# Spreading the clearing of the sum buffers over the lookup phase, and splitting the load and store semaphores of the first normalisation phase

A Trainium2 kernel in raw Bass, reviewed for correctness before it was run.

## The reference

~~~python
import numpy as np
import jax
import jax.numpy as jnp
def _softmax(x, axis=-1):
    return jax.nn.softmax(x, axis=axis)
def _gelu(x):
    return jax.nn.gelu(x, approximate=True)
def _silu(x):
    return jax.nn.silu(x)
def _sigmoid(x):
    return jax.nn.sigmoid(x)
def _layernorm(x, axis=-1, eps=1e-05):
    m = jnp.mean(x, axis=axis, keepdims=True)
    v = jnp.var(x, axis=axis, keepdims=True)
    return (x - m) / jnp.sqrt(v + eps)
def _scatter_add(tgt, idx, src, axis=0):
    return tgt.at[idx].add(src)
def _segment_sum(src, seg, n):
    return jax.ops.segment_sum(src, seg, n)
kernel_name = 'mk_gnn_resnorm_d2_gnn_r8_fb1a2a'
def setup_inputs(seed: int=0):
    np.random.seed(seed)
    _w = jnp.asarray
    def _rec_inputs():
        import jax
        import jax.numpy as jnp
        _gk = jax.random.key(seed)
        x = -0.000202 + 1 * jax.random.normal(jax.random.fold_in(_gk, 1), (12500, 128), jnp.float32)
        src = jax.random.randint(jax.random.fold_in(_gk, 2), (400000,), 0, 12500, jnp.int32)
        dst = jax.random.randint(jax.random.fold_in(_gk, 3), (400000,), 0, 12500, jnp.int32)
        _o = jnp.argsort(dst, stable=True)
        src = src[_o]
        dst = dst[_o]
        edge_attr_64 = -5.16925e-05 + 1.00005 * jax.random.normal(jax.random.fold_in(_gk, 11), (400000, 64), jnp.float32)
        return (x, src, dst, edge_attr_64)
    x, src, dst, edge_attr_64 = _rec_inputs()
    def _L0_gnn_setup():
        import jax, jax.numpy as jnp
        import numpy as np
        N_NODES = 6250
        key = jax.random.key(seed)
        k1, k2, k3, k4 = jax.random.split(key, 4)
        N, E, D_IN, D_OUT = (N_NODES, 200000, 128, 128)
        x = jax.random.normal(k1, (N, D_IN), dtype=jnp.float32)
        edge_index = jax.random.randint(k2, (2, E), 0, N, dtype=jnp.int64)
        W = jax.random.normal(k3, (D_IN, D_OUT), dtype=jnp.float32) * (1.0 / np.sqrt(D_IN))
        b = jax.random.normal(k4, (D_OUT,), dtype=jnp.float32) * 0.01
        return {'x': x, 'edge_index': edge_index, 'W': W, 'b': b}
    _L0_gnn_all = _L0_gnn_setup()
    _L0_gnn_in = {k: v for k, v in _L0_gnn_all.items() if k in ('W', 'b')}
    del _L0_gnn_all
    def _L1_gnn_setup():
        import jax, jax.numpy as jnp
        import numpy as np
        NEG_SLOPE = 0.2
        key = jax.random.key(seed)
        ks = jax.random.split(key, 10)
        N, E, D, ED = (12500, 200000, 128, 64)
        x = jax.random.normal(ks[0], (N, D), dtype=jnp.float32)
        edge_index = jax.random.randint(ks[1], (2, E), 0, N, dtype=jnp.int32)
        edge_attr = jax.random.normal(ks[2], (E, ED), dtype=jnp.float32)
        s = 1.0 / np.sqrt(D)
        W = jax.random.normal(ks[3], (D, D), dtype=jnp.float32) * s
        att_src = jax.random.normal(ks[4], (D,), dtype=jnp.float32) * s
        att_dst = jax.random.normal(ks[5], (D,), dtype=jnp.float32) * s
        bias = jnp.zeros((D,), dtype=jnp.float32)
        We = jax.random.normal(ks[6], (ED, D), dtype=jnp.float32) / np.sqrt(ED)
        be = jnp.zeros((D,), dtype=jnp.float32)
        return {'x': x, 'edge_index': edge_index, 'edge_attr': edge_attr, 'W': W, 'att_src': att_src, 'att_dst': att_dst, 'bias': bias, 'We': We, 'be': be}
    _L1_gnn_all = _L1_gnn_setup()
    _L1_gnn_in = {k: v for k, v in _L1_gnn_all.items() if k in ('W', 'att_src', 'att_dst', 'bias', 'We', 'be')}
    del _L1_gnn_all
    return {'x': x, 'src': src, 'dst': dst, 'edge_attr_64': edge_attr_64, 'L0_gnn_W': _L0_gnn_in['W'], 'L0_gnn_b': _L0_gnn_in['b'], 'L1_gnn_W': _L1_gnn_in['W'], 'L1_gnn_att_src': _L1_gnn_in['att_src'], 'L1_gnn_att_dst': _L1_gnn_in['att_dst'], 'L1_gnn_bias': _L1_gnn_in['bias'], 'L1_gnn_We': _L1_gnn_in['We'], 'L1_gnn_be': _L1_gnn_in['be']}
def reference(x, src, dst, edge_attr_64, L0_gnn_W, L0_gnn_b, L1_gnn_W, L1_gnn_att_src, L1_gnn_att_dst, L1_gnn_bias, L1_gnn_We, L1_gnn_be):
    import jax
    import jax.numpy as jnp
    def _L0_gnn_ref(x, edge_index, W, b):
        import jax, jax.numpy as jnp
        import numpy as np
        N_NODES = 6250
        N = x.shape[0]
        loops = jnp.arange(N, dtype=edge_index.dtype)
        row = jnp.concatenate([edge_index[0], loops])
        col = jnp.concatenate([edge_index[1], loops])
        deg = jax.ops.segment_sum(jnp.ones_like(col, dtype=x.dtype), col, num_segments=N)
        deg_inv_sqrt = jnp.where(deg > 0, jax.lax.rsqrt(jnp.maximum(deg, 1.0)), 0.0)
        norm = deg_inv_sqrt[row] * deg_inv_sqrt[col]
        xl = x @ W + b
        msg = norm[:, None] * xl[col]
        out = jax.ops.segment_sum(msg, row, num_segments=N)
        return out
    def _L1_gnn_ref(x, edge_index, edge_attr, W, att_src, att_dst, bias, We, be):
        import jax, jax.numpy as jnp
        import numpy as np
        NEG_SLOPE = 0.2
        N = x.shape[0]
        edge_feat = edge_attr @ We + be
        h = x @ W
        loop = jnp.arange(N, dtype=edge_index.dtype)
        src = jnp.concatenate([edge_index[0], loop])
        dst = jnp.concatenate([edge_index[1], loop])
        a_s = h @ att_src
        a_d = h @ att_dst
        e = jax.nn.leaky_relu(a_s[src] + a_d[dst], NEG_SLOPE)
        seg_max = jax.ops.segment_max(e, dst, num_segments=N)
        e = jnp.exp(e - seg_max[dst])
        denom = jax.ops.segment_sum(e, dst, num_segments=N)
        alpha = e / (denom[dst] + 1e-16)
        out = jax.ops.segment_sum(h[src] * alpha[:, None], dst, num_segments=N)
        return out + bias
    edge_index = jnp.stack([src, dst])
    x = _layernorm(x + _L0_gnn_ref(x, edge_index, L0_gnn_W, L0_gnn_b), axis=-1)
    x = _layernorm(x + _L1_gnn_ref(x, edge_index, edge_attr_64, L1_gnn_W, L1_gnn_att_src, L1_gnn_att_dst, L1_gnn_bias, L1_gnn_We, L1_gnn_be), axis=-1)
    return x
_drawn_inputs = setup_inputs
def setup_inputs(seed=0):
    import zlib
    import numpy as np
    out = dict(_drawn_inputs(seed))
    spreads = {'L1_gnn_bias': (0.0, 0.1), 'L1_gnn_be': (0.0, 0.1)}
    factors = {'L0_gnn_b': 3.97}
    for name, (base, spread) in spreads.items():
        noise = np.random.default_rng([zlib.crc32(name.encode()), seed]).standard_normal(out[name].shape)
        drawn = base * np.exp(spread * noise) if base else spread * noise
        out[name] = jnp.asarray(drawn.astype(out[name].dtype))
    for name, factor in factors.items():
        out[name] = (out[name] * factor).astype(out[name].dtype)
    return out
~~~

## The kernel before

This version passed the check below.

Parts that the change does not touch are left out, as marked.

~~~python
from contextlib import ExitStack
import concourse.bass as bass
from concourse import mybir
F32 = mybir.dt.float32
BF16 = mybir.dt.bfloat16
I32 = mybir.dt.int32
ALU = mybir.AluOpType
ACT = mybir.ActivationFunctionType
AX_X = mybir.AxisListType.X
P = 128
CHUNKS = 2
GE = CHUNKS * P
U = 8
COPIES = 4
STEP = 4
MASKED = 1e36
SLOPE = 0.2
EPS = 1e-5
TINY = 2.0 ** -12
HT = 4
HB = 4
HX = P + 2
def cdiv(a, b):
    return -(-a // b)
def after(eng, sem, count):
    if isinstance(count, int) and count <= 0:
        return
    eng.wait_ge(sem, count)
def ticks(eng, total, unroll, lag, emit, begin=None):
# ... lines 30 to 32 left out
    with eng.Fori(1, whole) as i:
        loaded = [begin(i)] if begin else []
        for u in range(unroll):
            emit(i, u, *loaded)
# ... lines 37 to 40 left out
def live(i, u, unroll, lag, total):
    return not isinstance(i, int) or 0 <= unroll * i + u - lag < total
def build(nc, x, src, dst, w0, b0, w1, att_src, att_dst, bias, out):
    N, D = x.shape
    E = src.shape[0]
    ET = E // P
    CH = max(c for c in range(1, P + 1) if ET % c == 0)
    RP = ET // CH
    RPP = cdiv(RP, HT) * HT
    NB = cdiv(N, P)
    STEPS = cdiv(NB + 1, STEP)
    NC = STEPS * STEP
    NP = NC * P
    G = E // GE + NB
    G = cdiv(G, U) * U
    assert COPIES == 2 * CHUNKS and CHUNKS == 2 and U % 4 == 0
    EP = E + GE
    TAIL = N - (STEPS - 1) * STEP * P
    BO = 2
    assert D == P and E % P == 0 and NB < P and 0 < TAIL < STEP * P
    edges = nc.dram_tensor("edges", (2, EP, 2), BF16, kind="Internal").ap()
    sums = [nc.dram_tensor(f"sums{k}", (NP + P, D), F32, kind="Internal").ap() for k in range(COPIES)]
    hx = nc.dram_tensor("hx", (NP, HX), F32, kind="Internal").ap()
    x1_dram = nc.dram_tensor("x1_dram", (NP, D), F32, kind="Internal").ap()
    def step_rows(t, s):
        return t[bass.ds(s * (STEP * P), STEP * P), :].rearrange("(q p) f -> p q f", p=P)
    def block_of(eng, g):
# ... lines 68 to 72 left out
    with ExitStack() as ctx:
        def sb(name, shape, dt=F32, to=ctx):
            return to.enter_context(nc.sbuf_tensor(name, shape, dt))
        def psum(name, shape, dt=F32, to=ctx):
            return to.enter_context(nc.psum_tensor(name, shape, dt))
        def sem(name):
            return ctx.enter_context(nc.semaphore(name))
        def sems(name, n):
            return [sem(f"{name}{k}") for k in range(n)]
        iota_row = sb("iota_row", [P, P])
# ... lines 83 to 94 left out
        node3 = sb("node3", [P, NC, 3])
        s_load = sems("s_load_", 2)
        s_iota = sem("s_iota")
        s_const = sem("s_const")
        s_cast = sem("s_cast")
        s_edges_out = sem("s_edges_out")
        s_zero = sem("s_zero")
        s_zero_out = sem("s_zero_out")
        s_bits = sem("s_bits")
        s_split = sem("s_split")
# ... lines 105 to 111 left out
        s_which = sem("s_which")
        s_found = sems("s_found_", 2)
        s_asfloat = sem("s_asfloat")
        s_less = sem("s_less")
        s_within = sem("s_within")
        s_lower = sem("s_lower")
        s_diff = sem("s_diff")
        s_hist = sem("s_hist")
        BATCHES = RPP // HT
        with ExitStack() as ph:
# ... lines 122 to 133 left out
            node = sb("node", [P, NC], F32, ph)
            row = sb("row", [P, 2, NC], F32, ph)
            which = sb("which", [P, 2, STEP], I32, ph)
            found = sb("found", [P, 2, STEP, CH], I32, ph)
            values = sb("values", [P, 2, STEP, CH], F32, ph)
            less = sb("less", [P, 2, STEP, CH], F32, ph)
            within = sb("within", [P, NC], F32, ph)
            lower = sb("lower", [P, NC + 1], F32, ph)
            part2 = sb("part2", [P, 2], F32, ph)
            diff = sb("diff", [P, 2, P], F32, ph)
            next_is = sb("next_is", [P, P], F32, ph)
            earlier = sb("earlier", [P, P], F32, ph)
            int_row = sb("int_row", [P, P], I32, ph)
            int_part = sb("int_part", [P, 1], I32, ph)
            int_base = sb("int_base", [P, NC], I32, ph)
            zeros = sb("zeros", [P, 25 * D], F32, ph)
            ps_hist = psum("ps_hist", [P, NB], F32, ph)
            ps_total = psum("ps_total", [P, P], F32, ph)
            ps_below = psum("ps_below", [P, NC], F32, ph)
            ps_deg = psum("ps_deg", [P, NC], F32, ph)
            with nc.Block() as block:
                @block.sync
                def _(sp):
                    sp.dma_start(dst_i[:, :], dst.rearrange("(p t) -> p t", p=P)).then_inc(s_load[0], 16)
                    sp.dma_start(src_i[:, :], src.rearrange("(p t) -> p t", p=P)).then_inc(s_load[1], 16)
                    sp.wait_ge(s_zero, 1)
                    rows = NP + P
                    chunk = 25 * P
                    n = 0
                    for k in range(COPIES):
                        for r in range(0, rows, chunk):
                            m = min(chunk, rows - r)
                            sp.dma_start(sums[k][r:r + m, :].rearrange("(p a) f -> p (a f)", p=P),
                                         zeros[:, 0:m // P * D]).then_inc(s_zero_out, 16)
                            n += 1
                    sp.wait_ge(s_cast, 8)
                    for k in range(2):
                        sp.dma_start(edges[k, 0:E, :].rearrange("(p t) c -> p (t c)", p=P),
                                     parts[:, k, :, :].rearrange("p t c -> p (t c)")).then_inc(s_edges_out, 16)
                        sp.dma_start(edges[k, E:EP, :].rearrange("(o t) c -> o (t c)", o=1),
                                     pad_parts[:, k, :, :].rearrange("p t c -> p (t c)")).then_inc(s_edges_out, 16)
                    sp.wait_ge(s_edges_out, 64)
                    sp.wait_ge(s_zero_out, 16 * n)
                @block.scalar
                def _(act):
                    def choose(i, u):
                        s = 2 * i + u
                        if isinstance(i, int) and s == 0:
                            act.wait_ge(s_find, 1)
                        if not isinstance(i, int) or i >= 1:
                            act.wait_ge(s_found[u], 16 * STEP * i)
                        act.nop(nofuse=True)
                        nc.scalar.copy(which[:, u, :], row[:, 0, bass.ds(s * STEP, STEP)]).then_inc(s_which, 1)
                    ticks(act, STEPS, 2, 0, choose)
                @block.gpsimd
                def _(pool):
                    nc.gpsimd.iota(int_row[:, :], [[1, P]], base=0, channel_multiplier=0).then_inc(s_iota, 1)
                    nc.gpsimd.iota(int_part[:, :], [[0, 1]], base=0, channel_multiplier=1).then_inc(s_iota, 1)
                    nc.gpsimd.iota(int_base[:, :], [[P, NC]], base=0, channel_multiplier=0).then_inc(s_iota, 1)
                    nc.gpsimd.memset(zeros[:, :], 0.0).then_inc(s_zero, 1)
                    dst_rows = dst.rearrange("(k c) -> k c", c=CH)
                    def find(i, u):
                        s = 2 * i + u
                        pool.wait_ge(s_which, s + 1)
                        after(pool, s_asfloat, s - 1)
                        pool.nop(nofuse=True)
                        for q in range(STEP):
                            pool.indirect_dma_start(
                                found[:, u, q, :], None, dst_rows,
                                bass.IndirectOffsetOnAxis(which[:, u, q:q + 1], 0)).then_inc(s_found[u], 16)
                    ticks(pool, STEPS, 2, 0, find)
                @block.vector
                def _(dve):
# ... lines 207 to 213 left out
                    dve.wait_ge(s_const, 6)
                    nc.vector.tensor_scalar(trash[:, :], iota_part[:, :], float(NP), None, ALU.add).then_inc(s_const, 1)
                    for tile, op in ((ident, ALU.is_equal), (earlier, ALU.is_lt), (upto, ALU.is_ge)):
                        nc.vector.tensor_scalar(tile[:, :], iota_row[:, :], iota_part[:, 0:1], None, op).then_inc(s_const, 1)
# ... lines 218 to 264 left out
                    nc.vector.memset(pad_parts[:, 1, :, 0], float(N % P)).then_inc(s_cast, 1)
                    nc.vector.memset(pad_parts[:, 0, :, 1], float(2 * NP)).then_inc(s_cast, 1)
                    nc.vector.memset(pad_parts[:, 1, :, 1], 0.0).then_inc(s_cast, 1)
                    def count(i, u):
                        s = 2 * i + u
                        if live(i, u, 2, 0, STEPS):
# ... lines 271 to 278 left out
                            nc.vector.tensor_reduce(within[:, bass.ds(s * STEP, STEP)], less[:, u, :, :],
                                                    op=ALU.add, axis=mybir.AxisListType.X).then_inc(s_within, 1)
                    ticks(dve, STEPS, 2, 0, count)
                    nc.vector.memset(lower[:, NC:NC + 1], float(E)).then_inc(s_lower, 1)
                    dve.wait_ge(s_find, 2)
                    dve.wait_ge(s_within, STEPS)
                    nc.vector.tensor_tensor(lower[:, 0:NC], row[:, 1, :], within[:, :], ALU.add).then_inc(s_lower, 1)
                    nc.vector.tensor_scalar(part2[:, 0:1], iota_part[:, :], 1.0, None, ALU.subtract).then_inc(s_diff, 1)
# ... lines 287 to 297 left out
                def _(pe):
                    for b in range(BATCHES):
                        pe.wait_ge(s_onehot, b + 1)
                        for j in range(HT):
                            last = nc.tensor.matmul(
                                ps_hist[:, :], onehots[:, b, 0:P, j], onehots[:, b, P:P + NB, j],
                                start=(b == 0 and j == 0), stop=(b == BATCHES - 1 and j == HT - 1))
                        last.then_inc(s_counted, 1)
                    pe.wait_ge(s_heads, 1)
# ... lines 307 to 313 left out
                    pe.matmul(ps_deg[:, :], diff[:, 1, :], lower[:, 1:NC + 1], start=False, stop=True).then_inc(s_hist, 1)
        s_w = sems("s_w_", 4)
        s_x = sems("s_x_", 2)
        s_xpad = sem("s_xpad")
        s_xt = sem("s_xt")
# ... lines 319 to 332 left out
        GW = 512
        GPARTS = cdiv(G, GW)
# ... lines 335 to 338 left out
        with ExitStack() as ph:
# ... lines 340 to 355 left out
            with nc.Block() as block:
                @block.gpsimd
                def _(pool):
                    nc.gpsimd.iota(gi[:, :], [[1, G]], base=0, channel_multiplier=0).then_inc(s_giota, 1)
                @block.sync
                def _(sp):
# ... lines 362 to 364 left out
                    def load(i, u):
                        s = 2 * i + u
                        after(sp, s_xt, s - 1)
                        if isinstance(i, int) and s == STEPS - 1:
                            sp.wait_ge(s_xpad, 1)
                            q = TAIL // P
                            if q:
                                sp.dma_start(xs[:, u, 0:q, :], x[N - TAIL:N - TAIL + q * P, :].rearrange(
                                    "(q p) f -> p q f", p=P)).then_inc(s_x[u], 16)
                            sp.dma_start(xs[0:TAIL - q * P, u, q, :], x[N - TAIL + q * P:N, :]).then_inc(s_x[u], 16)
                        else:
                            sp.dma_start(xs[:, u, :, :], step_rows(x, s)).then_inc(s_x[u], 16)
                    ticks(sp, STEPS, 2, 0, load)
                @block.tensor
                def _(pe):
# ... lines 380 to 390 left out
                    def step(i, u):
                        s = 2 * i + u
                        if live(i, u, 2, 0, STEPS):
                            last = isinstance(i, int) and s == STEPS - 1
                            pe.wait_ge(s_x[u], 16 * (i + 1) + (16 if last and TAIL // P else 0))
                            after(pe, s_xtc, s - 1)
                            for q in range(STEP):
# ... lines 398 to 421 left out
                def _(dve):
# ... lines 423 to 455 left out
                    nc.vector.tensor_scalar(group_edge[0:1, :], edge_base[0:1, :], float(E), None,
                                            ALU.min).then_inc(s_tabc, 1)
                    dve.wait_ge(s_sqrt, 1)
                    nc.vector.reciprocal(dis[:, :], root[:, :]).then_inc(s_dis, 1)
# ... lines 460 to 473 left out
                    LAST = STEPS - 1
# ... lines 475 to 497 left out
        def copy_of(u, j):
            return (CHUNKS * u + j) % COPIES
        with ExitStack() as ph:
            rows = sb("rows", [2, U, GE, 2], BF16, ph)
            ones_bf = sb("ones_bf", [2, P], BF16, ph)
            cols = sb("cols", [P, U, 2 * CHUNKS], F32, ph)
# ... lines 504 to 514 left out
            with nc.Block() as block:
                @block.sync
                def _(sp):
                    def load(i, u):
                        g = U * i + u
                        first = sp.value_load(group_edge[0:1, bass.ds(g, 1)], min_val=0, max_val=E)
                        after(sp, s_bc, g - U + 1)
                        sp.dma_start(rows[:, u, :, :].rearrange("o e c -> o (e c)"),
                                     edges[:, bass.ds(first, GE), :].rearrange("o e c -> o (e c)")
                                     ).then_inc(s_row[u], 16)
                    ticks(sp, G, U, 0, load)
                @block.tensor
                def _(pe):
                    pe.wait_ge(s_ones, 1)
                    LB = 2
                    def tick(i, u, blocks=None):
                        t = U * i + u
                        if live(i, u, U, 0, G):
# ... lines 533 to 535 left out
                            for c in range(2):
                                for j in range(CHUNKS):
                                    k = GE + CHUNKS * c + j
                                    pe.matmul(ps[:, k:k + 1], rows[:, u, j * P:(j + 1) * P, c], ones_bf[:, 0:1],
                                              start=True, stop=True)
                            pe.matmul(ps[:, 0:GE], ones_bf[:, :], rows[:, u, :, 0], start=True,
                                      stop=True).then_inc(s_bc, 1)
                        if live(i, u, U, 1, G):
# ... lines 544 to 550 left out
                        if live(i, u, U, LB, G):
                            v = u % 2
                            b = blocks[u] if blocks else block_of(pe, t - LB)
                            after(pe, s_msgc, t - 3)
                            pe.wait_ge(s_mixc, t - 1)
# ... lines 556 to 561 left out
                def _(dve):
                    nc.vector.memset(edge_tab[:, 4 * G:4 * (G + U)], 0.0)
                    nc.vector.memset(ones_bf[:, :], 1.0).then_inc(s_ones, 1)
                    def tick(i, u, blocks=None):
# ... lines 566 to 575 left out
                        if here:
                            b = blocks[BO + u] if blocks else block_of(dve, t)
                            if u % 4 == 0:
                                after(dve, s_saved, 2 * i + u // 4 - 1)
# ... lines 580 to 629 left out
                @block.gpsimd
                def _(pool):
                    def tick(i, u):
                        t = U * i + u
                        pool.wait_ge(s_idx, t + 1)
                        pool.wait_ge(s_msgc, t + 1)
                        for j in range(CHUNKS):
                            after(pool, s_scat[(u - 2) % 4][j], 16 * uses(i, u, 2, 4))
                            pool.nop(nofuse=True)
                            pool.indirect_dma_start(
                                sums[copy_of(u, j)], bass.IndirectOffsetOnAxis(idx[:, u % 4, j:j + 1], 0),
                                msg[:, u % 4, j, :], None, compute_op=ALU.add).then_inc(s_scat[u % 4][j], 16)
                    ticks(pool, G, U, 0, tick)
                    for v in range(4):
                        for j in range(CHUNKS):
                            pool.wait_ge(s_scat[v][j], 16 * (G // 4))
        s_in = sems("s_in_", 2)
        s_wl = sems("s_wl_", 3)
        s_wt = sem("s_wt")
        s_wtc = sem("s_wtc")
        s_wa = sem("s_wa")
        s_wcat = sem("s_wcat")
        s_sum = sem("s_sum")
        s_res = sem("s_res")
        s_st = sem("s_st")
        s_ag = sem("s_ag")
        s_rt = sem("s_rt")
        s_ri = sem("s_ri")
        s_x1n = sem("s_x1n")
        s_x1t = sem("s_x1t")
        s_x1tc = sem("s_x1tc")
        s_h = sem("s_h")
        s_hxc = sem("s_hxc")
        s_node = sem("s_node")
        s_hx1 = sem("s_hx1")
        s_out1 = sems("s_out1", 2)
        s_pad0 = sem("s_pad0")
        with ExitStack() as ph:
            w1_sb = sb("w1_sb", [P, D], F32, ph)
            w1t = sb("w1t", [P, D], F32, ph)
            att = sb("att", [P, 2], F32, ph)
            wcat = sb("wcat", [P, D + 2], F32, ph)
            xs = sb("xs4", [P, 2, STEP * D], F32, ph)
            cs = sb("cs4", [P, 2, COPIES, STEP * D], F32, ph)
            part_sums = sb("part_sums", [P, 2, 2, STEP * D], F32, ph)
            res = sb("res", [P, 2, 2, STEP, D], F32, ph)
            stats = sb("stats", [P, 2, STEP, 6], F32, ph)
            mv = sb("mv", [P, 2, STEP, 2], F32, ph)
            eps = sb("eps", [P, 1], F32, ph)
            rt = sb("rt", [P, 2, STEP], F32, ph)
            ri = sb("ri", [P, 2, STEP], F32, ph)
            x1 = sb("x1", [P, 2, STEP, D], F32, ph)
            x1T = sb("x1T", [P, 2, STEP * P], F32, ph)
            hxs = sb("hxs", [P, 2, STEP, HX], F32, ph)
            ps_t = [psum(f"ps_t{k}", [P, STEP * P], F32, ph) for k in range(2)]
            ps_h = [psum(f"ps_h{k}", [P, 2, 512], F32, ph) for k in range(2)]
            with nc.Block() as block:
                @block.sync
                def _(sp):
                    sp.dma_start(w1_sb[:, :], w1).then_inc(s_wl[0], 16)
                    sp.dma_start(att[:, 0:1], att_src.rearrange("(p o) -> p o", o=1)).then_inc(s_wl[1], 16)
                    sp.dma_start(att[:, 1:2], att_dst.rearrange("(p o) -> p o", o=1)).then_inc(s_wl[2], 16)
                    def load(i, u):
                        s = 2 * i + u
                        after(sp, s_res, 3 * (s - 1))
                        after(sp, s_sum, 3 * (s - 1))
                        if isinstance(i, int) and s == STEPS - 1:
                            sp.wait_ge(s_pad0, 1)
                            q = TAIL // P
                            if q:
                                sp.dma_start(xs[:, u, 0:q * D].rearrange("p (q f) -> p q f", f=D),
                                             x[N - TAIL:N - TAIL + q * P, :].rearrange("(q p) f -> p q f", p=P)
                                             ).then_inc(s_in[u], 16)
                            sp.dma_start(xs[0:TAIL - q * P, u, q * D:(q + 1) * D],
                                         x[N - TAIL + q * P:N, :]).then_inc(s_in[u], 16)
                        else:
                            sp.dma_start(xs[:, u, :].rearrange("p (q f) -> p q f", f=D),
                                         step_rows(x, s)).then_inc(s_in[u], 16)
                        for k in range(COPIES):
                            sp.dma_start(cs[:, u, k, :].rearrange("p (q f) -> p q f", f=D),
                                         step_rows(sums[k], s)).then_inc(s_in[u], 16)
                    ticks(sp, STEPS, 2, 0, load)
                @block.scalar
                def _(act):
                    act.wait_ge(s_wt, 1)
                    nc.scalar.copy(w1t[:, :], ps_t[0][:, 0:D]).then_inc(s_wtc, 1)
                    def step(i, u):
                        s = 2 * i + u
                        if live(i, u, 2, 0, STEPS):
                            act.wait_ge(s_ag, STEP * (s + 1))
                            nc.scalar.activation(rt[:, u, :], mv[:, u, :, 1], ACT.Sqrt, bias=eps[:, 0:1]).then_inc(s_rt, 1)
                        if live(i, u, 2, 1, STEPS):
                            v = 1 - u
                            act.wait_ge(s_x1t, s)
                            after(act, s_h, s - 2)
                            nc.scalar.copy(x1T[:, v, :], ps_t[v][:, :]).then_inc(s_x1tc, 1)
                            act.wait_ge(s_h, s)
                            if isinstance(i, int) and s == 1:
                                act.wait_ge(s_hx1, 2)
                            if not isinstance(i, int) or s - 1 >= 2:
                                act.wait_ge(s_out1[v], 32 * (i if u else i - 1))
                            got = ps_h[v][:, :, 0:2 * HX].rearrange("p a (q f) -> p a q f", f=HX)
                            hx4 = hxs[:, v, :, :].rearrange("p (a q) f -> p a q f", a=2)
                            nc.scalar.copy(hx4[:, :, :, 0:D], got[:, :, :, 0:D])
                            nc.scalar.copy(hx4[:, :, :, D + 1], got[:, :, :, D])
                            nc.scalar.copy(node3[:, bass.ds((s - 1) * STEP, STEP), :].rearrange(
                                "p (a q) c -> p a q c", a=2)[:, :, :, 0:3:2], got[:, :, :, D:D + 2])
                            nc.scalar.copy(
                                acc[:, bass.ds((s - 1) * (STEP * (P + 1)), STEP * (P + 1))].rearrange(
                                    "p (a q f) -> p a q f", a=2, f=P + 1)[:, :, :, 0:D], got[:, :, :, 0:D]
                            ).then_inc(s_hxc, 1)
                            act.wait_ge(s_hxc, s)
                            act.dma_start(step_rows(hx, s - 1), hxs[:, v, :, :]).then_inc(s_out1[v], 16)
                            act.dma_start(step_rows(x1_dram, s - 1), x1[:, v, :, :]).then_inc(s_out1[v], 16)
                    ticks(act, STEPS, 2, 1, step)
                    act.wait_ge(s_out1[0], 32 * cdiv(STEPS, 2))
                    act.wait_ge(s_out1[1], 32 * (STEPS // 2))
                @block.tensor
                def _(pe):
                    pe.wait_ge(s_wl[0], 16)
                    pe.transpose(ps_t[0][:, 0:D], w1_sb[:, :], ident[:, :]).then_inc(s_wt, 1)
                    pe.wait_ge(s_wtc, 1)
                    pe.wait_ge(s_wl[1], 16)
                    pe.wait_ge(s_wl[2], 16)
                    pe.matmul(ps_h[0][:, 0, 0:2], w1t[:, :], att[:, :], start=True, stop=True).then_inc(s_wa, 1)
                    pe.wait_ge(s_wcat, 2)
                    def step(i, u):
                        s = 2 * i + u
                        if live(i, u, 2, 0, STEPS):
                            pe.wait_ge(s_x1n, STEP * (s + 1))
                            after(pe, s_x1tc, s - 1)
                            for q in range(STEP):
                                t = pe.transpose(ps_t[u][:, q * P:(q + 1) * P], x1[:, u, q, :], ident[:, :])
                            t.then_inc(s_x1t, 1)
                        if live(i, u, 2, 1, STEPS):
                            v = 1 - u
                            pe.wait_ge(s_x1tc, s)
                            after(pe, s_hxc, s - 2)
                            for q in range(STEP):
                                m = pe.matmul(ps_h[v][:, q // 2, q % 2 * HX:q % 2 * HX + HX],
                                              x1T[:, v, q * P:(q + 1) * P], wcat[:, :], start=True, stop=True)
                            m.then_inc(s_h, 1)
                    ticks(pe, STEPS, 2, 1, step)
                @block.gpsimd
                def _(pool):
                    def add(i, u):
                        s = 2 * i + u
                        n = 1 + COPIES
                        tail = isinstance(i, int) and s == STEPS - 1
                        after(pool, s_res, 3 * (s - 2) + 1)
                        pool.wait_ge(s_in[u], 16 * n * (i + 1) + (16 if tail and TAIL // P else 0))
                        r0, r1 = (part_sums[:, u, k, :] for k in range(2))
                        nc.gpsimd.tensor_tensor(r0, cs[:, u, 0, :], cs[:, u, 1, :], ALU.add).then_inc(s_sum, 1)
                        nc.gpsimd.tensor_tensor(r1, cs[:, u, 2, :], cs[:, u, 3, :], ALU.add).then_inc(s_sum, 1)
                        pool.wait_ge(s_sum, 3 * s + 2)
                        nc.gpsimd.tensor_tensor(r0, r0, r1, ALU.add).then_inc(s_sum, 1)
                    ticks(pool, STEPS, 2, 0, add)
                @block.vector
                def _(dve):
                    nc.vector.memset(hxs[:, :, :, D], 1.0).then_inc(s_hx1, 1)
                    nc.vector.memset(acc[:, :].rearrange("p (b f) -> p b f", f=P + 1)[:, :, P], 1.0).then_inc(s_hx1, 1)
                    nc.vector.memset(eps[:, :], EPS)
                    dve.wait_ge(s_wl[0], 16)
                    nc.vector.tensor_copy(wcat[:, 0:D], w1_sb[:, :]).then_inc(s_wcat, 1)
                    dve.wait_ge(s_wa, 1)
                    nc.vector.tensor_scalar(wcat[:, D:D + 2], ps_h[0][:, 0, 0:2], -1.0, None, ALU.mult).then_inc(s_wcat, 1)
                    def step(i, u):
# ... lines 797 to 800 left out
                        def normalise(q):
                            nc.vector.tensor_scalar(x1[:, v, q, :], res[:, v, 0, q, :], mv[:, v, q, 0:1],
                                                    ri[:, v, q:q + 1], ALU.subtract, ALU.mult).then_inc(s_x1n, 1)
                        if here:
                            dve.wait_ge(s_sum, 3 * s + 3)
                            nc.vector.tensor_tensor(r0, part_sums[:, u, 0, :], y[:, bass.ds(s * (STEP * P), STEP * P)],
                                                    ALU.add).then_inc(s_res, 1)
                        if last:
                            dve.wait_ge(s_rt, s)
                            nc.vector.reciprocal(ri[:, v, :], rt[:, v, :]).then_inc(s_ri, 1)
                        if here:
                            dve.wait_ge(s_res, 3 * s + 1)
                            nc.vector.tensor_tensor(res[:, u, 1, :, :], res[:, u, 0, :, :],
                                                    dis[:, bass.ds(s * STEP, STEP)].unsqueeze(2).broadcast_to(
                                                        [P, STEP, D]), ALU.mult).then_inc(s_res, 1)
                        if last:
                            dve.wait_ge(s_ri, s)
                            if not isinstance(i, int) or s - 1 >= 2:
                                dve.wait_ge(s_out1[v], 32 * (i if u else i - 1))
                                after(dve, s_x1t, s - 2)
                            normalise(0)
                            normalise(1)
                        if here:
                            dve.wait_ge(s_res, 3 * s + 2)
                            nc.vector.tensor_tensor(r0, r1, xs[:, u, :], ALU.add).then_inc(s_res, 1)
                        if last:
                            normalise(2)
                            normalise(3)
                        if here:
                            dve.wait_ge(s_res, 3 * s + 3)
                            for q in range(STEP):
                                nc.vector.bn_stats(stats[:, u, q, :], res[:, u, 0, q, :]).then_inc(s_st, 1)
                            dve.wait_ge(s_st, STEP * (s + 1))
                            dve.nop(nofuse=True)
                            for q in range(STEP):
                                nc.vector.bn_aggr(mv[:, u, q, :], stats[:, u, q, :]).then_inc(s_ag, 1)
                    for t in range(2):
                        step(0, t)
                    with dve.Fori(1, (STEPS - 1) // 2) as i:
# ... lines 840 to 847 left out
                    nc.vector.scalar_tensor_tensor(out=node3[:, :, 1], in0=node3[:, :, 0], scalar=SLOPE,
                                                   in1=node3[:, :, 0], op0=ALU.mult, op1=ALU.min).then_inc(s_node, 1)
                    dve.wait_ge(s_node, 2)
        yctx.close()
        s_ix = sem("s_ix")
        s_gath = sems("s_gath_", U)
        s_mask = sem("s_mask")
        s_sc = sem("s_sc")
# ... lines 856 to 865 left out
        LM, LE, LC, LA = 3, 3, 4, 6
        with ExitStack() as ph:
            gidx = sb("gidx", [P, U, CHUNKS], I32, ph)
            dsts = sb("dsts", [P, U, CHUNKS], F32, ph)
            rows = sb("grows", [P, U, CHUNKS, HX], F32, ph)
            mask = sb("mask", [P, 4, CHUNKS, P], BF16, ph)
            sc = sb("sc", [P, 2, CHUNKS, P], F32, ph)
# ... lines 873 to 883 left out
            with nc.Block() as block:
                @block.gpsimd
                def _(pool):
                    def tick(i, u):
                        t = U * i + u
                        if u % 4 == 0:
                            pool.wait_ge(s_ix, 2 * i + u // 4 + 1)
                        after(pool, s_agg, t - U + 1)
                        pool.nop(nofuse=True)
                        for j in range(CHUNKS):
                            pool.indirect_dma_start(rows[:, u, j, :], None, hx,
                                                    bass.IndirectOffsetOnAxis(gidx[:, u, j:j + 1], 0)
                                                    ).then_inc(s_gath[u], 16)
                    ticks(pool, G, U, 0, tick)
                @block.scalar
                def _(act):
                    def tick(i, u):
                        t = U * i + u
                        if live(i, u, U, 0, G):
# ... lines 903 to 906 left out
                            for j in range(CHUNKS):
                                a = nc.scalar.activation(sc[:, v, j, :], mask[:, u % 4, j, :], ACT.Identity,
                                                         bias=rows[:, u, j, D + 1:D + 2])
                            a.then_inc(s_sc, 1)
                        if live(i, u, U, LE, G):
# ... lines 912 to 925 left out
                def _(pe):
                    def tick(i, u):
# ... lines 928 to 943 left out
                        if live(i, u, U, LC, G):
# ... lines 945 to 947 left out
                            for j in range(CHUNKS):
                                m = pe.matmul(ps_a[v][:, :], we[:, v, j * P:(j + 1) * P], rows[:, w, j, 0:P + 1],
                                              start=(j == 0), stop=(j == CHUNKS - 1))
                            m.then_inc(s_agg, 1)
                    ticks(pe, G, U, LC, tick)
                @block.vector
                def _(dve):
# ... lines 955 to 959 left out
                    def tick(i, u, blocks=None):
# ... lines 961 to 980 left out
                        if scored:
                            nc.vector.tensor_scalar(z[:, v, :], ps_s[w][:, :], old[:, 2:3], old[:, 0:1],
                                                    ALU.add, ALU.min, accum_out=new[:, v, 0:1]).then_inc(s_z, 1)
                            nc.vector.tensor_copy(old_max[:, v, :], old[:, 1:2])
                        if summed:
# ... lines 986 to 1025 left out
        with ExitStack() as ph:
# ... lines 1027 to 1036 left out
            with nc.Block() as block:
                @block.sync
                def _(sp):
                    sp.dma_start(bias_bc[:, :], bias.rearrange("(o f) -> o f", o=1).broadcast_to([P, D])
                                 ).then_inc(s_bias, 16)
                    def load(i, u):
                        s = 2 * i + u
                        after(sp, s_o, 3 * (s - 1))
                        sp.dma_start(xs[:, u, :, :], step_rows(x1_dram, s)).then_inc(s_xin[u], 16)
                    ticks(sp, STEPS, 2, 0, load)
                @block.scalar
                def _(act):
                    def root(i, u):
# ... lines 1050 to 1060 left out
                        else:
                            act.dma_start(step_rows(out, s), res[:, u, :, :]).then_inc(s_store[u], 16)
                    ticks(act, STEPS, 2, 0, root)
                    act.wait_ge(s_store[1], 16 * (STEPS // 2))
                    act.wait_ge(s_store[0], 16 * cdiv(STEPS, 2) + (16 if TAIL // P else 0))
                @block.vector
                def _(dve):
# ... lines 1068 to 1104 left out
def kernel(**inputs):
# ... lines 1106 to 1111 left out
    for name in names:
        a = np.ascontiguousarray(inputs[name])
        arrays[f"in_{name}"] = a
        args.append(nc.dram_tensor(f"in_{name}", a.shape, mybir.dt.from_np(a.dtype), kind="ExternalInput").ap())
    out = nc.dram_tensor("out_0", inputs["x"].shape, F32, kind="ExternalOutput").ap()
# ... lines 1117 to 1120 left out
~~~

## The change

The change takes queue time off two critical paths. In the first phase only one of the four `sums` copies is cleared before the edge tables are written. The other three are cleared in smaller pieces, paced by `s_within`, while the row lookups run.
In the first normalisation phase the four partial sums are loaded ahead of the residual `x`, each under its own semaphore, so GpSimd can begin adding before the previous residual buffer is free. The store of `x1` is issued as soon as its rows are normalised, separately from the store of `hx`, so each buffer is released by its own store.

~~~diff
--- before.py
+++ after.py
@@ -145,9 +145,9 @@
             earlier = sb("earlier", [P, P], F32, ph)
             int_row = sb("int_row", [P, P], I32, ph)
             int_part = sb("int_part", [P, 1], I32, ph)
             int_base = sb("int_base", [P, NC], I32, ph)
-            zeros = sb("zeros", [P, 25 * D], F32, ph)
+            zeros = sb("zeros", [P, 13 * D], F32, ph)
             ps_hist = psum("ps_hist", [P, NB], F32, ph)
             ps_total = psum("ps_total", [P, P], F32, ph)
             ps_below = psum("ps_below", [P, NC], F32, ph)
             ps_deg = psum("ps_deg", [P, NC], F32, ph)
@@ -155,26 +155,29 @@
                 @block.sync
                 def _(sp):
                     sp.dma_start(dst_i[:, :], dst.rearrange("(p t) -> p t", p=P)).then_inc(s_load[0], 16)
                     sp.dma_start(src_i[:, :], src.rearrange("(p t) -> p t", p=P)).then_inc(s_load[1], 16)
+                    size = 13 * P
+                    pieces = [(k, r) for k in range(COPIES) for r in range(0, NP + P, size)]
+                    first = len(pieces) // COPIES
+                    def clear(k, r):
+                        m = min(size, NP + P - r)
+                        sp.dma_start(sums[k][r:r + m, :].rearrange("(p a) f -> p (a f)", p=P),
+                                     zeros[:, 0:m // P * D]).then_inc(s_zero_out, 16)
                     sp.wait_ge(s_zero, 1)
-                    rows = NP + P
-                    chunk = 25 * P
-                    n = 0
-                    for k in range(COPIES):
-                        for r in range(0, rows, chunk):
-                            m = min(chunk, rows - r)
-                            sp.dma_start(sums[k][r:r + m, :].rearrange("(p a) f -> p (a f)", p=P),
-                                         zeros[:, 0:m // P * D]).then_inc(s_zero_out, 16)
-                            n += 1
+                    for k, r in pieces[:first]:
+                        clear(k, r)
                     sp.wait_ge(s_cast, 8)
                     for k in range(2):
                         sp.dma_start(edges[k, 0:E, :].rearrange("(p t) c -> p (t c)", p=P),
                                      parts[:, k, :, :].rearrange("p t c -> p (t c)")).then_inc(s_edges_out, 16)
                         sp.dma_start(edges[k, E:EP, :].rearrange("(o t) c -> o (t c)", o=1),
                                      pad_parts[:, k, :, :].rearrange("p t c -> p (t c)")).then_inc(s_edges_out, 16)
+                    for n, (k, r) in enumerate(pieces[first:]):
+                        sp.wait_ge(s_within, min(n + 1, STEPS))
+                        clear(k, r)
                     sp.wait_ge(s_edges_out, 64)
-                    sp.wait_ge(s_zero_out, 16 * n)
+                    sp.wait_ge(s_zero_out, 16 * len(pieces))
                 @block.scalar
                 def _(act):
                     def choose(i, u):
                         s = 2 * i + u
@@ -643,8 +646,9 @@
                     for v in range(4):
                         for j in range(CHUNKS):
                             pool.wait_ge(s_scat[v][j], 16 * (G // 4))
         s_in = sems("s_in_", 2)
+        s_xres = sems("s_xres_", 2)
         s_wl = sems("s_wl_", 3)
         s_wt = sem("s_wt")
         s_wtc = sem("s_wtc")
         s_wa = sem("s_wa")
@@ -661,9 +665,10 @@
         s_h = sem("s_h")
         s_hxc = sem("s_hxc")
         s_node = sem("s_node")
         s_hx1 = sem("s_hx1")
-        s_out1 = sems("s_out1", 2)
+        s_outh = sems("s_outh", 2)
+        s_outx = sems("s_outx", 2)
         s_pad0 = sem("s_pad0")
         with ExitStack() as ph:
             w1_sb = sb("w1_sb", [P, D], F32, ph)
             w1t = sb("w1t", [P, D], F32, ph)
@@ -690,25 +695,25 @@
                     sp.dma_start(att[:, 0:1], att_src.rearrange("(p o) -> p o", o=1)).then_inc(s_wl[1], 16)
                     sp.dma_start(att[:, 1:2], att_dst.rearrange("(p o) -> p o", o=1)).then_inc(s_wl[2], 16)
                     def load(i, u):
                         s = 2 * i + u
+                        after(sp, s_sum, 3 * (s - 2) + 2)
+                        for k in range(COPIES):
+                            sp.dma_start(cs[:, u, k, :].rearrange("p (q f) -> p q f", f=D),
+                                         step_rows(sums[k], s)).then_inc(s_in[u], 16)
                         after(sp, s_res, 3 * (s - 1))
-                        after(sp, s_sum, 3 * (s - 1))
                         if isinstance(i, int) and s == STEPS - 1:
                             sp.wait_ge(s_pad0, 1)
                             q = TAIL // P
                             if q:
                                 sp.dma_start(xs[:, u, 0:q * D].rearrange("p (q f) -> p q f", f=D),
                                              x[N - TAIL:N - TAIL + q * P, :].rearrange("(q p) f -> p q f", p=P)
-                                             ).then_inc(s_in[u], 16)
+                                             ).then_inc(s_xres[u], 16)
                             sp.dma_start(xs[0:TAIL - q * P, u, q * D:(q + 1) * D],
-                                         x[N - TAIL + q * P:N, :]).then_inc(s_in[u], 16)
+                                         x[N - TAIL + q * P:N, :]).then_inc(s_xres[u], 16)
                         else:
                             sp.dma_start(xs[:, u, :].rearrange("p (q f) -> p q f", f=D),
-                                         step_rows(x, s)).then_inc(s_in[u], 16)
-                        for k in range(COPIES):
-                            sp.dma_start(cs[:, u, k, :].rearrange("p (q f) -> p q f", f=D),
-                                         step_rows(sums[k], s)).then_inc(s_in[u], 16)
+                                         step_rows(x, s)).then_inc(s_xres[u], 16)
                     ticks(sp, STEPS, 2, 0, load)
                 @block.scalar
                 def _(act):
                     act.wait_ge(s_wt, 1)
@@ -722,13 +727,15 @@
                             v = 1 - u
                             act.wait_ge(s_x1t, s)
                             after(act, s_h, s - 2)
                             nc.scalar.copy(x1T[:, v, :], ps_t[v][:, :]).then_inc(s_x1tc, 1)
+                            act.wait_ge(s_x1n, STEP * s)
+                            act.dma_start(step_rows(x1_dram, s - 1), x1[:, v, :, :]).then_inc(s_outx[v], 16)
                             act.wait_ge(s_h, s)
                             if isinstance(i, int) and s == 1:
                                 act.wait_ge(s_hx1, 2)
                             if not isinstance(i, int) or s - 1 >= 2:
-                                act.wait_ge(s_out1[v], 32 * (i if u else i - 1))
+                                act.wait_ge(s_outh[v], 16 * (i if u else i - 1))
                             got = ps_h[v][:, :, 0:2 * HX].rearrange("p a (q f) -> p a q f", f=HX)
                             hx4 = hxs[:, v, :, :].rearrange("p (a q) f -> p a q f", a=2)
                             nc.scalar.copy(hx4[:, :, :, 0:D], got[:, :, :, 0:D])
                             nc.scalar.copy(hx4[:, :, :, D + 1], got[:, :, :, D])
@@ -738,13 +745,13 @@
                                 acc[:, bass.ds((s - 1) * (STEP * (P + 1)), STEP * (P + 1))].rearrange(
                                     "p (a q f) -> p a q f", a=2, f=P + 1)[:, :, :, 0:D], got[:, :, :, 0:D]
                             ).then_inc(s_hxc, 1)
                             act.wait_ge(s_hxc, s)
-                            act.dma_start(step_rows(hx, s - 1), hxs[:, v, :, :]).then_inc(s_out1[v], 16)
-                            act.dma_start(step_rows(x1_dram, s - 1), x1[:, v, :, :]).then_inc(s_out1[v], 16)
+                            act.dma_start(step_rows(hx, s - 1), hxs[:, v, :, :]).then_inc(s_outh[v], 16)
                     ticks(act, STEPS, 2, 1, step)
-                    act.wait_ge(s_out1[0], 32 * cdiv(STEPS, 2))
-                    act.wait_ge(s_out1[1], 32 * (STEPS // 2))
+                    for stored in (s_outh, s_outx):
+                        act.wait_ge(stored[0], 16 * cdiv(STEPS, 2))
+                        act.wait_ge(stored[1], 16 * (STEPS // 2))
                 @block.tensor
                 def _(pe):
                     pe.wait_ge(s_wl[0], 16)
                     pe.transpose(ps_t[0][:, 0:D], w1_sb[:, :], ident[:, :]).then_inc(s_wt, 1)
@@ -773,12 +780,10 @@
                 @block.gpsimd
                 def _(pool):
                     def add(i, u):
                         s = 2 * i + u
-                        n = 1 + COPIES
-                        tail = isinstance(i, int) and s == STEPS - 1
                         after(pool, s_res, 3 * (s - 2) + 1)
-                        pool.wait_ge(s_in[u], 16 * n * (i + 1) + (16 if tail and TAIL // P else 0))
+                        pool.wait_ge(s_in[u], 16 * COPIES * (i + 1))
                         r0, r1 = (part_sums[:, u, k, :] for k in range(2))
                         nc.gpsimd.tensor_tensor(r0, cs[:, u, 0, :], cs[:, u, 1, :], ALU.add).then_inc(s_sum, 1)
                         nc.gpsimd.tensor_tensor(r1, cs[:, u, 2, :], cs[:, u, 3, :], ALU.add).then_inc(s_sum, 1)
                         pool.wait_ge(s_sum, 3 * s + 2)
@@ -815,13 +820,15 @@
                                                         [P, STEP, D]), ALU.mult).then_inc(s_res, 1)
                         if last:
                             dve.wait_ge(s_ri, s)
                             if not isinstance(i, int) or s - 1 >= 2:
-                                dve.wait_ge(s_out1[v], 32 * (i if u else i - 1))
+                                dve.wait_ge(s_outx[v], 16 * (i if u else i - 1))
                                 after(dve, s_x1t, s - 2)
                             normalise(0)
                             normalise(1)
                         if here:
+                            tail = isinstance(i, int) and s == STEPS - 1
+                            dve.wait_ge(s_xres[u], 16 * (i + 1) + (16 if tail and TAIL // P else 0))
                             dve.wait_ge(s_res, 3 * s + 2)
                             nc.vector.tensor_tensor(r0, r1, xs[:, u, :], ALU.add).then_inc(s_res, 1)
                         if last:
                             normalise(2)
~~~

## The check

The check is the build for the chip, then a run in the instruction-level simulator with its race detector on. The run must end, and the outputs must be finite and agree with the reference within bounds. The ways it can end:

A. it passes
B. a data race: two accesses to the same memory (SBUF, PSUM or DRAM) that nothing orders, a PSUM bank conflict among them
C. a semaphore race: a wait that different increments can meet, or an increment or clear that is not ordered with a wait and can change what the wait sees
D. deadlock or hang: instructions wait on each other for ever, whether the build finds the cycle, the simulator stops, or the run times out
E. NaN or inf turns up in an output or on the way
F. wrong values: finite, but they differ from the reference by more than the check allows
G. a read of memory that was never written or still holds another tile's data, or an access out of bounds
H. the build refuses the kernel: no space, an operand or instruction that the hardware rules do not allow, or a check of the builder such as low-precision accumulation
I. the chip stops the program with an error

## The review, before the run

Sizes: N=12500, E=400000, NB=98, STEPS=25, NC=100, NP=12800, TAIL=212 and TAIL//P=1.

**Clearing.**
- `NP + P` is 12928 rows. With `size` = 1664 each copy has 7 full pieces plus one of 1280 rows. That gives 32 disjoint pieces, and `first` is 8.
- The widest read is `zeros[:, 0:13 * D]`, exactly the new tile. The last piece reads 10·D. Both row counts divide by 128.
- The memset of `zeros` is ordered by `sp.wait_ge(s_zero, 1)`.
- The 24 later pieces wait for `s_within` at 1 to 24. VectorE raises it 25 times, once per `count` step.
- That chain uses `s_find`, `s_which`, `s_found` and the input `dst`. Nothing visible in it waits for a later SP action, so no cycle appears.
- The end waits are 64 for the edges (4 DMAs) and 512 for 32 clears. Both come before the block ends, so `zeros` is not freed early and later phases see cleared rows.

**`cs` buffers.**
- SP rewrites `cs[:, u]` for step s after `s_sum >= 3*(s-2)+2`. Only the first two adds of step s-2 read `cs`; the third reads `part_sums`. The bound is tight but sufficient.
- All `s_sum` increments come from GpSimd in order. The unchanged `pool.wait_ge(s_sum, 3 * s + 2)` already relied on that.
- The counts are -4 and -1 for s=0 and 1, which `after` skips. The first dynamic count is 2.
- `s_in[u]` now gains 64 per use, and GpSimd waits for `16 * COPIES * (i + 1)`. Step s+2 cannot raise it early, because its loads follow adds that come after step s's wait.

**`xs` buffers.**
- The reload still waits for `s_res >= 3*(s-1)`, the last VectorE read of step s-2.
- `s_sum` no longer implies that the residual arrived, and VectorE gets an explicit `s_xres[u]` wait before the `r1 + xs` add.
- At the tail (i=12, u=0) twelve earlier loads give 192 and two tail DMAs add 32. The wait is 16·13+16 = 224, an exact match.
- The pad is ordered by `s_pad0`. Step 22's load has landed before it, because VectorE already waited for that load.

**`x1` and `hxs`.**
- The early `x1` store waits for `s_x1n >= STEP*s`, all four normalisations of step s-1.
- VectorE rewrites `x1[:, v]` after `s_outx[v]` reaches 16·i (u=1) or 16·(i-1) (u=0). Steps 0..2i-2 of parity 0 are i stores, and steps 1..2i-3 of parity 1 are i-1 stores, so both match.
- The PE reader is covered separately by `after(dve, s_x1t, s - 2)`.
- `hxs` uses the same counts on `s_outh`, waited by ScalarE, its per-step writer. The store still follows `s_hxc`.
- Only one store per parity is in flight on each semaphore. As the Trainium skill's "DMA: Bandwidth & Descriptors" page states, only the full increment means all data landed, and these waits use full multiples of 16.
- The final waits are 16·13 and 16·12 for both pairs, matching 13 even and 12 odd steps.

**Deadlock in this phase.** VectorE step s needs ScalarE's `x1` store of step s-3, issued in ScalarE step s-2. That needs only step s-3's normalisation and transposes. SP step s waits for VectorE step s-2, whose `xs` was issued two SP steps earlier. Tail `cs` loads precede the `s_pad0` wait and do not touch `xs`. No cycle was found.

**Other.** PSUM guards (`s_x1tc`, `s_hxc`, `s_wtc`) and arithmetic order are unchanged. Net four semaphores are added; a rough count stays below the 256 on the core, of which some are reserved. An unshown use of the removed `s_out1` would break the build, though none is visible.

The least trusted place is the relaxed `s_sum` wait before the `cs` loads, together with the new `s_xres` wait that replaces what the old `s_in` implied. Both hold with numbers.

Chances: A 91%, B 3%, C 2%, D 1%, E 0.5%, F 0.5%, G 0.5%, H 1%, I 0.5%.

Forecast: A.

## The result

The version passed the check.

## Which parts matter

Each of these was run through the same check:

- the change without its part at lines 702 to 726 (from `).then_inc(s_in[u], 16)`) of the kernel before: failed with a data race ("RaceCondition: Single-core race (core 0) / WRITE(cs4) without proper synchronization with prior op WRITE(cs4) that updates s_in_0 to 16, but this WRITE only waited on s_in_0 >= 0. Both are SDMA packets (numbered per (queue, engine) ring, over the whole run, in the order their producers registered them): prior is packets on HWDGE queue of SP (qSPDynamicHW) engines 0,1,2,3,4,5,6,7,8,9,10,11,12,13,14,15 (#1733 on engine 0); current is packets on HWDGE queue of SP (qSPDynamicHW) engines 0,1,2,3,4,5,6,7,8,9,10,11,12,13,14,15 (#1738 on engine 0): same ring (en")

## Why

The pass shows that the kernel's waits as a whole, those in the lines left out among them, suffice in this simulator run. The reasons below come from the lines. The one run with a part left out tests a coarse piece of them.

**`cs` and its loads.** SP now fills `cs[:, u]` ahead of the residual, after `after(sp, s_sum, 3 * (s - 2) + 2)`. GpSimd raises `s_sum` three times a step, and only the first two adds read `cs`. For s=2 the wait is 2, and for s=3 it is 5; both mean that the two reading adds of step s-2 are done. Those adds stood behind `pool.wait_ge(s_in[u], 16 * COPIES * (i + 1))`, so the four earlier loads had landed before the slot is written again. A wait one lower would let a load overwrite `cs[:, u, 2, :]` and `cs[:, u, 3, :]` under the second add (not run).

**What the partial run shows.** By the hunk headers, lines 702 to 726 hold the three moves from `s_in` to `s_xres`, the removal of the old `cs` loads, and the early `x1` store. Without them the new loads at the head of `load` stay, and the old ones follow in the same step with no wait on `s_in` between. The tool names exactly that: "WRITE(cs4) without proper synchronization with prior op WRITE(cs4) that updates s_in_0 to 16". The value 16 is the first increment of `s_in[0]`, which is the load for k=0 of step 0. Being on the same HWDGE queue did not count as order. So the old loads had to go when the new ones came. The run stopped there and says nothing of the exact count in the `s_sum` wait.

**`xs`.** Formerly `s_in` covered the residual too, and VectorE learned of it through `s_sum`. That link is gone, and `dve.wait_ge(s_xres[u], ...)` replaces it. For s=24, i is 12 and the wait is 16·13+16 = 224; twelve single loads and two tail loads give 192+32. Without the extra 16, the wait could pass at 208 with part of the tail still in flight (not run). A later load of the same slot waits for `s_res >= 3*(s-1)`, so it cannot raise the count early.

**`x1` and `hxs`.** Each slot now waits for its own store. With u=1, steps 0, 2, ..., 2i-2 make i stores; with u=0, steps 1, 3, ..., 2i-3 make i-1. The lines ask for 16·i and 16·(i-1) on `s_outx[v]` and `s_outh[v]`. Keeping the old factor of 32 would ask for increments that no longer come in time (not run). `act.wait_ge(s_x1n, STEP * s)` stands before the early store.

**Clearing.** There are 32 pieces over disjoint rows. `s_zero` orders the memset of `zeros`, and the end wait is 16·32 = 512. The `s_within` waits only pace the issue, from 1 to 24 against 25 increments; the `min` never takes effect at this size.

**Not settled.** No run takes out the clearing part, the `s_xres` wait or the `s_x1n` wait alone. The last may be redundant, since the transposes behind `s_x1t` already waited for the same count. Whether the change saves time is not shown either.

## On a chip

The pass says nothing of speed: whether the paced clears and the earlier loads help on a chip rests on nothing shown. The tight release of `cs` needs the `s_sum` increment to mean that all eight GpSimd cores have finished reading; the Trainium skill's "GPSIMD Engine Reference" says that an instruction completes only when reads and writes are done on all eight. No run on a chip is shown.

## The review in hindsight

The forecast was right. The deciding step was to ask what the old waits had implied: "`s_sum` no longer implies that the residual arrived, and VectorE gets an explicit `s_xres[u]` wait". It then worked the tail out to 224 on both sides. Together with "Only the first two adds of step s-2 read `cs`; the third reads `part_sums`" this closes the place it trusted least. The partial run failed at the `cs` loads, the same area, though for doubled loads and not for a wrong count.

One argument is thinner than it sounds. "That needs only step s-3's normalisation and transposes" leaves out what stands earlier in ScalarE's own order. Before the store in ScalarE step s-2 come the square root of that step behind `s_ag`, `after(act, s_h, s - 2)`, and the `hx` work of the trip before. All of these wait on work of steps before VectorE's step s (VectorE, PE, the stores and ScalarE's own copies, with the loads and GpSimd adds behind them), and no cycle shows, but the review should have listed them.

## What to carry to other kernels

When one semaphore is split into several, list what each old wait implied for every reader, and find the new wait that takes over each implication. Recount every multiple, the tail trip included. When a load is moved earlier, check that the old one is gone: two DMA writes to one slot with no wait between were reported as a race here, even on the same queue. When a buffer is released at its last reader, check that every reader on every engine or queue is covered by a wait, as `x1` here has both `s_outx` and `s_x1t`, and count the increments up to that reader's completion.
